# First raw-Bass version of the polynomial-graph top-4 GNN layer with residual layernorm: five engine programs, split-fp16 squaring of the adjacency, gathered combine

A Trainium2 kernel in raw Bass, reviewed for correctness before it was run.

## The reference

~~~python
import numpy as np
import jax
import jax.numpy as jnp
def _softmax(x, axis=-1):
    return jax.nn.softmax(x, axis=axis)
def _gelu(x):
    return jax.nn.gelu(x, approximate=True)
def _silu(x):
    return jax.nn.silu(x)
def _sigmoid(x):
    return jax.nn.sigmoid(x)
def _layernorm(x, axis=-1, eps=1e-05):
    m = jnp.mean(x, axis=axis, keepdims=True)
    v = jnp.var(x, axis=axis, keepdims=True)
    return (x - m) / jnp.sqrt(v + eps)
def _scatter_add(tgt, idx, src, axis=0):
    return tgt.at[idx].add(src)
def _segment_sum(src, seg, n):
    return jax.ops.segment_sum(src, seg, n)
kernel_name = 'mk_adj_resnorm_d1_adj_r2_c4870f'
def setup_inputs(seed: int=0):
    np.random.seed(seed)
    _w = jnp.asarray
    def _rec_inputs():
        import jax
        import jax.numpy as jnp
        _gk = jax.random.key(seed)
        x = -0.001547 + 1.001 * jax.random.normal(jax.random.fold_in(_gk, 1), (1354, 64), jnp.float32)
        _w = (1.0 + jnp.arange(1354, dtype=jnp.float32)) ** (-0.5)
        _w = _w / _w.mean()
        _pij = jnp.clip(0.0118168 * _w[:, None] * _w[None, :], 0.0, 1.0)
        _a = jax.random.uniform(jax.random.fold_in(_gk, 2), (1354, 1354)) < _pij
        _a = jnp.logical_or(_a, jnp.eye(1354, dtype=bool))
        _af = _a.astype(jnp.float32)
        _af = _af * jax.random.uniform(jax.random.fold_in(_gk, 3), (1354, 1354), jnp.float32, 0.05, 1)
        adj = _af
        return (x, adj)
    x, adj = _rec_inputs()
    def _L0_gnn_setup():
        import jax, jax.numpy as jnp
        import numpy as np
        def _laplacian(A):
            d = jnp.sum(A, axis=-1)
            dinv = 1.0 / jnp.sqrt(d)
            return A * dinv[:, None] * dinv[None, :]
        def _poly(A, theta):
            t = jax.nn.sigmoid(theta)
            N = A.shape[-1]
            P = jnp.eye(N, dtype=A.dtype)
            seg = P
            for i in range(theta.shape[0]):
                seg = seg @ A
                P = P + seg * t[i]
            return P
        key = jax.random.key(seed)
        k1, k2, k3, k4 = jax.random.split(key, 4)
        N, DIN, DOUT, K_CHEB = (2048, 64, 64, 2)
        return {'x': jax.random.normal(k1, (N, DIN), dtype=jnp.float32), 'A': jax.random.uniform(k2, (N, N), dtype=jnp.float32), 'theta': jax.random.normal(k3, (K_CHEB,), dtype=jnp.float32), 'W': jax.random.normal(k4, (DOUT, DIN), dtype=jnp.float32) / np.float32(np.sqrt(DIN)), 'b': jnp.zeros((DOUT,), dtype=jnp.float32), 'k': 4}
    _L0_gnn_all = _L0_gnn_setup()
    _L0_gnn_in = {k: v for k, v in _L0_gnn_all.items() if k in ('theta', 'W', 'b')}
    del _L0_gnn_all
    return {'x': x, 'adj': adj, 'L0_gnn_theta': _L0_gnn_in['theta'], 'L0_gnn_W': _L0_gnn_in['W'], 'L0_gnn_b': _L0_gnn_in['b']}
def reference(x, adj, L0_gnn_theta, L0_gnn_W, L0_gnn_b):
    import jax
    import jax.numpy as jnp
    def _L0_gnn_ref(x, A, theta, W, b, k):
        import jax, jax.numpy as jnp
        import numpy as np
        def _laplacian(A):
            d = jnp.sum(A, axis=-1)
            dinv = 1.0 / jnp.sqrt(d)
            return A * dinv[:, None] * dinv[None, :]
        def _poly(A, theta):
            t = jax.nn.sigmoid(theta)
            N = A.shape[-1]
            P = jnp.eye(N, dtype=A.dtype)
            seg = P
            for i in range(theta.shape[0]):
                seg = seg @ A
                P = P + seg * t[i]
            return P
        S = _laplacian(A)
        S = _poly(S, theta)
        S = _laplacian(S)
        rank = jnp.argsort(jnp.argsort(-S, axis=-1), axis=-1)
        mask = jnp.where(rank < k, jnp.float32(1.0), jnp.float32(0.0))
        S = S * mask
        x = S @ x
        return x @ W.T + b
    x = _layernorm(x + _L0_gnn_ref(x, adj, L0_gnn_theta, L0_gnn_W, L0_gnn_b, 4), axis=-1)
    return x
_drawn_inputs = setup_inputs
def setup_inputs(seed=0):
    import zlib
    import numpy as np
    out = dict(_drawn_inputs(seed))
    spreads = {'L0_gnn_b': (0.0, 0.1)}
    factors = {'L0_gnn_theta': 64.0}
    for name, (base, spread) in spreads.items():
        noise = np.random.default_rng([zlib.crc32(name.encode()), seed]).standard_normal(out[name].shape)
        drawn = base * np.exp(spread * noise) if base else spread * noise
        out[name] = jnp.asarray(drawn.astype(out[name].dtype))
    for name, factor in factors.items():
        out[name] = (out[name] * factor).astype(out[name].dtype)
    return out
~~~

## The kernel

A first version; none has passed the check yet.

The kernel keeps the 1354×1354 adjacency in SBUF, scales each row by 2^15/d, and splits it into fp16 high and low parts. It squares the scaled matrix on TensorE with three products, using TensorE transposes for the first three row tiles and DMA transposes for the rest. Both Laplacian scalings become a column factor F and a positive row factor G, so the top four are picked from the column-scaled polynomial and weighted afterwards. Four gathered rows of x·Wᵀ per node are combined with x + b and layer-normalised, with semaphores pipelining all engines over two PSUM groups and three product slots.

~~~python
import concourse.bass as bass
from concourse import mybir
from concourse.alu_op_type import AluOpType as ALU
from contextlib import ExitStack
def build_poly_top4_gnn(nc, x, x_t, adj, theta, w_t, b, out):
    fp32, fp16, u32 = mybir.dt.float32, mybir.dt.float16, mybir.dt.uint32
    ACT = mybir.ActivationFunctionType
    N, C = x.shape
    P = 128
    T = -(-N // P)
    LAST = N - (T - 1) * P
    NP = T * P
    PITCH = (T - 1) * P + 16 * -(-LAST // 16)
    BANK = 512
    CHUNKS = [(c, min(c + BANK, N)) for c in range(0, N, BANK)]
    S = 2.0 ** 15
    TOPK = 4
    NT = 3
    SLOTS = 3
    EPS = 1e-5
    rows = lambda t: P if t < T - 1 else LAST
    ctx = ExitStack()
    with ctx:
        sb = lambda name, shape, dt: ctx.enter_context(nc.sbuf_tensor(name, shape, dt))
        sem = lambda name: ctx.enter_context(nc.semaphore(name))
        A = sb("A", [P, T, N], fp32)
        R = sb("R", [P, T, 2, NP], fp16)
        RT = sb("RT", [P, 2 * T, PITCH], fp16)
        prod = sb("prod", [P, SLOTS, N], fp32)
        row_a = sb("row_a", [P, N], fp32)
        row_b = sb("row_b", [P, N], fp32)
        ident = sb("ident", [P, P], fp16)
        dS = sb("dS", [P, T], fp32)
        rdS = sb("rdS", [P, T], fp32)
        c0 = sb("c0", [P, T], fp32)
        Dp = sb("Dp", [P, 32], fp32)
        Up = sb("Up", [P, 32], fp32)
        Fp = sb("Fp", [P, 32], fp32)
        col_t = sb("col_t", [P, 32], fp32)
        uraw = sb("uraw", [P, T], fp32)
        wraw = sb("wraw", [P, T], fp32)
        rD = sb("rD", [P, T], fp32)
        d2 = sb("d2", [P, T], fp32)
        E = sb("E", [P, T], fp32)
        G = sb("G", [P, T], fp32)
        th = sb("th", [P, 2], fp32)
        t01 = sb("t01", [P, 2], fp32)
        t0s = sb("t0s", [P, 1], fp32)
        t1s = sb("t1s", [P, 1], fp32)
        eps = sb("eps", [P, 1], fp32)
        b_row = sb("b_row", [P, C], fp32)
        top = sb("top", [P, 8], fp32)
        idx = sb("idx", [P, 2, 8], u32)
        wgt = sb("wgt", [P, 2, TOPK], fp32)
        stats = sb("stats", [P, 6], fp32)
        mv = sb("mv", [P, 2, 2], fp32)
        std = sb("std", [P, 2], fp32)
        rstd = sb("rstd", [P, 1], fp32)
        xt_sb = prod[0:C, 0, :]
        y_sb = prod[:, 1, 0:T * C]
        wt_sb = prod[0:C, 2, 0:C]
        z = row_b[:, 0:2 * TOPK * C].rearrange("p (s k c) -> p s k c", s=2, k=TOPK)
        xres = row_b[:, 512:512 + T * C].rearrange("p (t c) -> p t c", t=T)
        o = row_b[:, 512 + T * C:512 + T * C + 2 * C].rearrange("p (s c) -> p s c", s=2)
        acc = ctx.enter_context(nc.psum_tensor("acc", [P, 2, 3 * BANK], fp32))
        tp = ctx.enter_context(nc.psum_tensor("tp", [P, 2, 8 * P], fp16))
        y_dram = nc.dram_tensor("y_scratch", (N, C), fp32, kind="Internal").ap()
        col_dram = [nc.dram_tensor(f"col_scratch{n}", (NP,), fp32, kind="Internal").ap() for n in range(3)]
        adj_landed = [sem(f"adj_landed{t}") for t in range(T)]
        rows_landed = sem("rows_landed")
        small_landed = sem("small_landed")
        theta_landed = sem("theta_landed")
        b_landed = sem("b_landed")
        xres_landed = sem("xres_landed")
        cleared = sem("cleared")
        ident0 = sem("ident0")
        ident_ready = sem("ident_ready")
        cols_set = sem("cols_set")
        sums_ready = sem("sums_ready")
        rd_ready = sem("rd_ready")
        hi_ready = sem("hi_ready")
        lo_ready = sem("lo_ready")
        t_ready = sem("t_ready")
        t0_ready = sem("t0_ready")
        y_acc = sem("y_acc")
        y_copied = sem("y_copied")
        y_stored = sem("y_stored")
        tp_ready = sem("tp_ready")
        tp_copied = sem("tp_copied")
        rt_landed = sem("rt_landed")
        acc_ready = sem("acc_ready")
        last_chunk = sem("last_chunk")
        prod_ready = sem("prod_ready")
        slot_free = sem("slot_free")
        D_ready = sem("D_ready")
        E_ready = sem("E_ready")
        rd2_ready = sem("rd2_ready")
        colt_ready = sem("colt_ready")
        col_stored = [sem(f"col_stored{n}") for n in range(3)]
        row_landed = [sem(f"row_landed{n}") for n in range(3)]
        row_free = sem("row_free")
        picks_ready = sem("picks_ready")
        z_landed = [sem(f"z_landed{n}") for n in range(2)]
        z_used = sem("z_used")
        mv_ready = sem("mv_ready")
        std_ready = sem("std_ready")
        o_ready = sem("o_ready")
        o_stored = [sem(f"o_stored{n}") for n in range(2)]
        dve_done = sem("dve_done")
        block = ctx.enter_context(nc.Block())
        @block.sync
        def _(sp):
            for t in range(T):
                sp.dma_start(A[0:rows(t), t, :], adj[t * P:t * P + rows(t), :]).then_inc(adj_landed[t], 16)
            for t in range(T):
                sp.wait_ge(adj_landed[t], 16)
                sp.sem_inc(rows_landed, 1)
            for i in range(NT, T):
                n = P if i < T - 1 else PITCH - (T - 1) * P
                sp.wait_ge(lo_ready, i + 1)
                if i == NT:
                    sp.wait_ge(cleared, 2)
                for part in range(2):
                    sp.dma_start_transpose(RT[:, part * T:(part + 1) * T, i * P:i * P + n],
                                           R[0:n, i, part, :]).then_inc(rt_landed, 16)
                sp.wait_ge(rt_landed, 32 * (i - NT + 1))
            for i in range(T):
                sp.wait_ge(o_ready, i + 1)
                if i >= 2:
                    sp.wait_ge(o_stored[i % 2], 16 * (i // 2))
                sp.dma_start(out[i * P:i * P + rows(i), :], o[0:rows(i), i % 2, :]).then_inc(o_stored[i % 2], 16)
            sp.wait_ge(o_stored[0], 16 * (T - T // 2))
            sp.wait_ge(o_stored[1], 16 * (T // 2))
        @block.gpsimd
        def _(pool):
            nc.gpsimd.memset(ident[:, :], 0.0).then_inc(ident0, 1)
            pool.wait_ge(ident0, 1)
            nc.gpsimd.affine_select(out=ident[:, :], in_=ident[:, :], compare_op=ALU.not_equal, fill=1.0,
                                    base=0, pattern=[[-1, P]], channel_multiplier=1).then_inc(ident_ready, 1)
            nc.gpsimd.memset(R[:, 0:T - 1, :, N:NP], 0.0).then_inc(cleared, 1)
            nc.gpsimd.memset(R[:, T - 1, :, :], 0.0).then_inc(cleared, 1)
            for n, (row, free) in enumerate([(row_a, 0), (row_b, 0), (row_a, 1)]):
                pool.wait_ge(colt_ready, n + 1)
                for q in range(4):
                    dst = col_dram[n].rearrange("(t q c) -> q t c", q=4, c=32)[q]
                    pool.dma_start(dst, col_t[32 * q:32 * q + T, :]).then_inc(col_stored[n], 16)
                pool.wait_ge(col_stored[n], 64)
                if free:
                    pool.wait_ge(row_free, free)
                pool.dma_start(row[:, :], col_dram[n][0:N].partition_broadcast(P)).then_inc(row_landed[n], 16)
            xv = x[0:(T - 1) * P, :].rearrange("(t p) c -> p t c", p=P)
            pool.dma_start(xres[:, 0:T - 1, :], xv).then_inc(xres_landed, 16)
            pool.dma_start(xres[0:LAST, T - 1, :], x[(T - 1) * P:N, :]).then_inc(xres_landed, 16)
            pool.wait_ge(y_stored, 32)
            for i in range(T):
                m = rows(i)
                pool.wait_ge(picks_ready, i + 1)
                if i >= 2:
                    pool.wait_ge(z_used, i - 1)
                for k in range(TOPK):
                    pool.indirect_dma_start(z[0:m, i % 2, k, :], None, y_dram[:, :],
                                            bass.IndirectOffsetOnAxis(ap=idx[0:m, i % 2, k:k + 1], axis=0)
                                            ).then_inc(z_landed[i % 2], 16)
        @block.scalar
        def _(act):
            act.dma_start(xt_sb, x_t[:, :]).then_inc(small_landed, 16)
            act.dma_start(wt_sb, w_t[:, :]).then_inc(small_landed, 16)
            act.dma_start(th[:, :], theta.partition_broadcast(P)).then_inc(theta_landed, 16)
            act.dma_start(b_row[:, :], b.partition_broadcast(P)).then_inc(b_landed, 16)
            act.wait_ge(theta_landed, 16)
            nc.scalar.activation(t01[:, :], th[:, :], ACT.Sigmoid).then_inc(t_ready, 1)
            def row_sum(t):
                m = P if t is None else rows(t)
                act.wait_ge(rows_landed, t + 1)
                if t == T - 1:
                    act.wait_ge(cleared, 2)
                nc.scalar.activation(R[0:m, t, 0, 0:N], A[0:m, t, :], ACT.Copy, scale=1.0 / S,
                                     accum_out=dS[0:m, t:t + 1]).then_inc(sums_ready, 1)
            def hi_part(t):
                m = rows(t)
                act.wait_ge(rd_ready, t + 1)
                nc.scalar.activation(R[0:m, t, 0, 0:N], A[0:m, t, :], ACT.Copy,
                                     scale=rdS[0:m, t:t + 1]).then_inc(hi_ready, 1)
            act.wait_ge(cols_set, 1)
            row_sum(0)
            for t in range(1, T):
                row_sum(t)
                hi_part(t - 1)
                if t == 2:
                    act.wait_ge(y_acc, 1)
                    nc.scalar.activation(y_sb[:, 0:(T - 1) * C], acc[:, 1, 0:(T - 1) * C], ACT.Copy).then_inc(y_copied, 1)
                    nc.scalar.activation(y_sb[0:LAST, (T - 1) * C:T * C], acc[0:LAST, 1, (T - 1) * C:T * C],
                                         ACT.Copy).then_inc(y_copied, 1)
                    act.wait_ge(y_copied, 2)
                    act.dma_start(y_dram[0:(T - 1) * P, :].rearrange("(t p) c -> p t c", p=P),
                                  y_sb[:, 0:(T - 1) * C].rearrange("p (t c) -> p t c", c=C)).then_inc(y_stored, 16)
                    act.dma_start(y_dram[(T - 1) * P:N, :],
                                  y_sb[0:LAST, (T - 1) * C:T * C]).then_inc(y_stored, 16)
            hi_part(T - 1)
            act.wait_ge(cols_set, 2)
            act.wait_ge(rd_ready, T)
            nc.scalar.activation(Dp[:, 0:T], rdS[:, :], ACT.Sqrt, scale=1.0 / S).then_inc(D_ready, 1)
            def take_product(i):
                g, s, m = i % 2, i % SLOTS, rows(i)
                act.wait_ge(acc_ready, i + 1)
                if i < SLOTS:
                    act.wait_ge(y_stored, 32)
                else:
                    act.wait_ge(slot_free, i - SLOTS + 1)
                nc.scalar.activation(prod[0:m, s, :], acc[0:m, g, 0:N], ACT.Copy,
                                     scale=t1s[0:m, :]).then_inc(prod_ready, 1)
            def take_std(i):
                m = rows(i)
                act.wait_ge(mv_ready, i + 1)
                nc.scalar.activation(std[0:m, i % 2:i % 2 + 1], mv[0:m, i % 2, 1:2], ACT.Sqrt,
                                     bias=eps[0:m, :]).then_inc(std_ready, 1)
            act.wait_ge(t0_ready, 1)
            for i in range(SLOTS):
                take_product(i)
            act.wait_ge(rd2_ready, 1)
            nc.scalar.activation(E[:, :], d2[:, :], ACT.Sqrt).then_inc(E_ready, 1)
            for i in range(SLOTS, T - 1):
                take_product(i)
                take_std(i - SLOTS)
            for i in range(T - 1 - SLOTS, T - 1):
                take_std(i)
            act.wait_ge(slot_free, T - SLOTS)
            for c, (c0_, c1_) in enumerate(CHUNKS):
                act.wait_ge(last_chunk, c + 1)
                nc.scalar.activation(prod[0:LAST, (T - 1) % SLOTS, c0_:c1_], acc[0:LAST, (T - 1) % 2, c0_:c1_],
                                     ACT.Copy, scale=t1s[0:LAST, :]).then_inc(prod_ready, 1)
            take_std(T - 1)
        @block.vector
        def _(dve):
            count = [0]
            def then(ins):
                count[0] += 1
                ins.then_inc(dve_done, 1)
                dve.wait_ge(dve_done, count[0])
            nc.vector.memset(dS[:, :], 1.0)
            nc.vector.memset(uraw[:, :], 1.0)
            nc.vector.memset(wraw[:, :], 1.0)
            nc.vector.memset(rdS[:, :], 1.0).then_inc(cols_set, 1)
            nc.vector.memset(eps[:, :], EPS)
            nc.vector.memset(Up[:, :], 0.0)
            nc.vector.memset(Fp[:, :], 0.0)
            then(nc.vector.memset(Dp[:, :], 0.0))
            dve.wait_ge(t_ready, 1)
            nc.vector.tensor_scalar(t0s[:, :], t01[:, 0:1], 1.0 / S, None, ALU.mult)
            nc.vector.tensor_scalar(t1s[:, :], t01[:, 1:2], 1.0 / (S * S), None, ALU.mult).then_inc(t0_ready, 1)
            dve.wait_ge(t0_ready, 1)
            nc.vector.engine_nop().then_inc(cols_set, 1)
            def reciprocal_sum(t):
                m = rows(t)
                dve.wait_ge(sums_ready, t + 1)
                nc.vector.reciprocal(rdS[0:m, t:t + 1], dS[0:m, t:t + 1]).then_inc(rd_ready, 1)
            def lo_part(t):
                m = rows(t)
                dve.wait_ge(hi_ready, t + 1)
                nc.vector.scalar_tensor_tensor(out=R[0:m, t, 1, 0:N], in0=A[0:m, t, :], scalar=rdS[0:m, t:t + 1],
                                               in1=R[0:m, t, 0, 0:N], op0=ALU.mult, op1=ALU.subtract
                                               ).then_inc(lo_ready, 1)
            fills = [(b0, min(b0 + 8, 2 * T)) for b0 in range(0, 2 * T, 8)]
            reciprocal_sum(0)
            for t in range(T):
                if t + 1 < T:
                    reciprocal_sum(t + 1)
                else:
                    dve.wait_ge(cleared, 2)
                lo_part(t)
                if t < NT:
                    for n, (b0, b1) in enumerate(fills):
                        f = len(fills) * t + n
                        dve.wait_ge(tp_ready, f + 1)
                        nc.vector.tensor_copy(RT[:, b0:b1, t * P:(t + 1) * P],
                                              tp[:, f % 2, 0:(b1 - b0) * P].rearrange("p (b c) -> p b c", c=P)
                                              ).then_inc(tp_copied, 1)
            dve.wait_ge(D_ready, 1)
            nc.vector.transpose(col_t[:, :], Dp[:, :]).then_inc(colt_ready, 1)
            nc.vector.tensor_scalar(c0[:, :], rdS[:, :], t0s[:, :], None, ALU.mult)
            nc.vector.reciprocal(rD[:, :], Dp[:, 0:T])
            dve.wait_ge(row_landed[0], 16)
            for t in range(T):
                m = rows(t)
                last = nc.vector.scalar_tensor_tensor(out=row_b[0:m, :], in0=A[0:m, t, :], scalar=1.0,
                                                      in1=row_a[0:m, :], op0=ALU.mult, op1=ALU.mult,
                                                      accum_out=uraw[0:m, t:t + 1])
            then(last)
            then(nc.vector.scalar_tensor_tensor(out=Up[:, 0:T], in0=uraw[:, :], scalar=1.0 / S, in1=rdS[:, :],
                                                op0=ALU.mult, op1=ALU.mult))
            dve.wait_ge(col_stored[0], 64)
            nc.vector.transpose(col_t[:, :], Up[:, :]).then_inc(colt_ready, 1)
            dve.wait_ge(row_landed[1], 16)
            for t in range(T):
                m = rows(t)
                last = nc.vector.scalar_tensor_tensor(out=row_a[0:m, :], in0=A[0:m, t, :], scalar=1.0,
                                                      in1=row_b[0:m, :], op0=ALU.mult, op1=ALU.mult,
                                                      accum_out=wraw[0:m, t:t + 1])
            last.then_inc(row_free, 1)
            dve.wait_ge(row_free, 1)
            then(nc.vector.scalar_tensor_tensor(out=wraw[:, :], in0=wraw[:, :], scalar=1.0 / S, in1=rdS[:, :],
                                                op0=ALU.mult, op1=ALU.mult))
            then(nc.vector.tensor_scalar(wraw[:, :], wraw[:, :], t01[:, 1:2], None, ALU.mult))
            then(nc.vector.scalar_tensor_tensor(out=d2[:, :], in0=Up[:, 0:T], scalar=t01[:, 0:1], in1=wraw[:, :],
                                                op0=ALU.mult, op1=ALU.add))
            then(nc.vector.tensor_tensor(d2[:, :], d2[:, :], rD[:, :], ALU.mult))
            then(nc.vector.tensor_scalar(d2[:, :], d2[:, :], 1.0, None, ALU.add))
            nc.vector.reciprocal(d2[:, :], d2[:, :]).then_inc(rd2_ready, 1)
            dve.wait_ge(E_ready, 1)
            nc.vector.tensor_tensor(G[:, :], E[:, :], rD[:, :], ALU.mult)
            then(nc.vector.tensor_tensor(Fp[:, 0:T], E[:, :], Dp[:, 0:T], ALU.mult))
            dve.wait_ge(col_stored[1], 64)
            nc.vector.transpose(col_t[:, :], Fp[:, :]).then_inc(colt_ready, 1)
            dve.wait_ge(xres_landed, 32)
            dve.wait_ge(b_landed, 16)
            nc.vector.tensor_tensor(xres[:, 0:T - 1, :], xres[:, 0:T - 1, :],
                                    b_row[:, :].unsqueeze(1).to_broadcast([P, T - 1, C]), ALU.add)
            then(nc.vector.tensor_tensor(xres[0:LAST, T - 1, :], xres[0:LAST, T - 1, :], b_row[0:LAST, :], ALU.add))
            def add_first_order(i, a, z_):
                m, s = rows(i), i % SLOTS
                then(nc.vector.scalar_tensor_tensor(out=prod[0:m, s, a:z_], in0=A[0:m, i, a:z_],
                                                    scalar=c0[0:m, i:i + 1], in1=prod[0:m, s, a:z_],
                                                    op0=ALU.mult, op1=ALU.add))
                if a <= i * P < z_:
                    then(nc.vector.tensor_tensor(prod[0:m, s, i * P:i * P + m], prod[0:m, s, i * P:i * P + m],
                                                 ident[0:m, 0:m], ALU.add))
            def scale_columns(i, a, z_):
                m, s = rows(i), i % SLOTS
                then(nc.vector.tensor_tensor(prod[0:m, s, a:z_], prod[0:m, s, a:z_], row_a[0:m, a:z_], ALU.mult))
            def pick(i):
                m, s = rows(i), i % SLOTS
                then(nc.vector.max(top[0:m, :], prod[0:m, s, :]))
                if i >= 2:
                    dve.wait_ge(z_landed[i % 2], 64 * (i // 2))
                nc.vector.max_index(idx[0:m, i % 2, :], top[0:m, :], prod[0:m, s, :]).then_inc(slot_free, 1)
                nc.vector.tensor_scalar(wgt[0:m, i % 2, :], top[0:m, 0:TOPK], G[0:m, i:i + 1], None,
                                        ALU.mult).then_inc(picks_ready, 1)
            def combine(i):
                m, s = rows(i), i % 2
                dve.wait_ge(z_landed[s], 64 * (i // 2 + 1))
                dve.wait_ge(picks_ready, i + 1)
                if i >= 2:
                    dve.wait_ge(o_stored[s], 16 * (i // 2))
                src = xres[0:m, i, :]
                for k in range(TOPK):
                    ins = nc.vector.scalar_tensor_tensor(out=o[0:m, s, :], in0=z[0:m, s, k, :],
                                                         scalar=wgt[0:m, s, k:k + 1], in1=src,
                                                         op0=ALU.mult, op1=ALU.add)
                    if k == TOPK - 1:
                        ins.then_inc(z_used, 1)
                        dve.wait_ge(z_used, i + 1)
                    else:
                        then(ins)
                    src = o[0:m, s, :]
                then(nc.vector.bn_stats(stats[0:m, :], o[0:m, s, :]))
                nc.vector.bn_aggr(mv[0:m, s, :], stats[0:m, :]).then_inc(mv_ready, 1)
            def normalise(i):
                m, s = rows(i), i % 2
                dve.wait_ge(std_ready, i + 1)
                then(nc.vector.reciprocal(rstd[0:m, :], std[0:m, s:s + 1]))
                nc.vector.tensor_scalar(o[0:m, s, :], o[0:m, s, :], mv[0:m, s, 0:1], rstd[0:m, :],
                                        ALU.subtract, ALU.mult).then_inc(o_ready, 1)
            for i in range(T - 1):
                dve.wait_ge(prod_ready, i + 1)
                add_first_order(i, 0, N)
                if i == 0:
                    dve.wait_ge(row_landed[2], 16)
                scale_columns(i, 0, N)
                pick(i)
                if i >= 2:
                    normalise(i - 2)
                if i >= 1:
                    combine(i - 1)
            normalise(T - 3)
            combine(T - 2)
            normalise(T - 2)
            for c, (a, z_) in enumerate(CHUNKS):
                dve.wait_ge(prod_ready, T + c)
                add_first_order(T - 1, a, z_)
                scale_columns(T - 1, a, z_)
            pick(T - 1)
            combine(T - 1)
            normalise(T - 1)
        @block.tensor
        def _(pe):
            pe.wait_ge(small_landed, 32)
            for t in range(T):
                m = rows(t)
                last = nc.tensor.matmul(acc[0:m, 1, t * C:(t + 1) * C], xt_sb[:, t * P:t * P + m], wt_sb,
                                        start=True, stop=True)
            last.then_inc(y_acc, 1)
            pe.wait_ge(ident_ready, 1)
            pe.wait_ge(cleared, 1)
            def transpose_rows(t):
                pe.wait_ge(lo_ready, t + 1)
                for n, b0 in enumerate(range(0, 2 * T, 8)):
                    f = 3 * t + n
                    if f >= 2:
                        pe.wait_ge(tp_copied, f - 1)
                    for j in range(b0, min(b0 + 8, 2 * T)):
                        part, k = j // T, j % T
                        last = nc.tensor.transpose(tp[:, f % 2, (j - b0) * P:(j - b0 + 1) * P],
                                                   R[:, t, part, k * P:(k + 1) * P], ident[:, :])
                    last.then_inc(tp_ready, 1)
            PAIRS = [(0, 0), (0, 1), (1, 0)]
            def products(g, i, m, k, first, final, chunks=CHUNKS):
                for pi, (pa, pb) in enumerate(PAIRS):
                    for a, z_ in chunks:
                        last = nc.tensor.matmul(acc[0:m, g, a:z_],
                                                RT[:, pa * T + k, bass.ds(i * P, m)], R[:, k, pb, a:z_],
                                                start=first and pi == 0, stop=final and pi == len(PAIRS) - 1)
                return last
            def early_products(k, first, final):
                last0 = products(0, 0, P, k, first, final)
                last1 = products(1, 1, P, k, first, final)
                return last0, last1
            transpose_rows(0)
            transpose_rows(1)
            pe.wait_ge(tp_copied, 6)
            pe.wait_ge(y_copied, 2)
            early_products(0, True, False)
            transpose_rows(2)
            pe.wait_ge(cleared, 2)
            for k in range(1, T):
                pe.wait_ge(lo_ready, k + 1)
                last0, last1 = early_products(k, False, k == T - 1)
            last0.then_inc(acc_ready, 1)
            last1.then_inc(acc_ready, 1)
            def product_tile(i, g, m):
                for k in range(T):
                    last = products(g, i, m, k, k == 0, k == T - 1)
                last.then_inc(acc_ready, 1)
            pe.wait_ge(tp_copied, 9)
            with pe.Fori(2, T - 2, 2) as i:
                for h in range(2):
                    pe.wait_ge(prod_ready, i + (h - 1))
                    if h == 0:
                        pe.wait_ge(rt_landed, (i - 2) * 32)
                    else:
                        pe.wait_ge(rt_landed, (i - 1) * 32)
                    product_tile(i + h, h, P)
            pe.wait_ge(prod_ready, T - 2)
            pe.wait_ge(rt_landed, 32 * (T - NT))
            for chunk in CHUNKS:
                for k in range(T):
                    last = products(0, T - 1, LAST, k, k == 0, k == T - 1, [chunk])
                last.then_inc(last_chunk, 1)
    return nc
def kernel(x, adj, L0_gnn_theta, L0_gnn_W, L0_gnn_b):
    import numpy as np
    import concourse.bacc as bacc
    from concourse.bass_utils import run_bass_kernel_spmd
    nc = bacc.Bacc("TRN2", target_bir_lowering=False, num_devices=1)
    x, adj, w = np.asarray(x), np.asarray(adj), np.asarray(L0_gnn_W)
    arrays = {
        "x_dram": np.ascontiguousarray(x),
        "xt_dram": np.ascontiguousarray(x.T),
        "adj_dram": np.ascontiguousarray(adj),
        "theta_dram": np.ascontiguousarray(L0_gnn_theta),
        "wt_dram": np.ascontiguousarray(w.T),
        "b_dram": np.ascontiguousarray(L0_gnn_b),
    }
    args = [nc.dram_tensor(n, a.shape, mybir.dt.from_np(a.dtype), kind="ExternalInput").ap() for n, a in arrays.items()]
    out = nc.dram_tensor("out_dram", x.shape, mybir.dt.from_np(x.dtype), kind="ExternalOutput").ap()
    build_poly_top4_gnn(nc, *args, out)
    return run_bass_kernel_spmd(nc, [arrays], core_ids=[0]).results[0]["out_dram"]
~~~

## The check

The check is the build for the chip, then a run in the instruction-level simulator with its race detector on. The run must end, and the outputs must be finite and agree with the reference within bounds. The ways it can end:

A. it passes
B. a data race: two accesses to the same memory (SBUF, PSUM or DRAM) that nothing orders, a PSUM bank conflict among them
C. a semaphore race: a wait that different increments can meet, or an increment or clear that is not ordered with a wait and can change what the wait sees
D. deadlock or hang: instructions wait on each other for ever, whether the build finds the cycle, the simulator stops, or the run times out
E. NaN or inf turns up in an output or on the way
F. wrong values: finite, but they differ from the reference by more than the check allows
G. a read of memory that was never written or still holds another tile's data, or an access out of bounds
H. the build refuses the kernel: no space, an operand or instruction that the hardware rules do not allow, or a check of the builder such as low-precision accumulation
I. the chip stops the program with an error

## The review, before the run

Sizes: N=1354, T=11, LAST=74, NP=1408, PITCH=1360, three chunks, SLOTS=3.

**Space.** A takes 59576 B per partition, R 61952, RT 59840, prod 16248, the two rows 10832, `ident` 256 and the small tensors about 1.4 KB. The sum is about 210.1 KB against about 212,800 B, so roughly 2.7 KB remains for padding. PSUM is six banks of `acc` plus two of `tp`, exactly eight. Every matmul output stays inside one bank.

**Algebra.** R/S = D²A, so P = D⁻¹(I + t0·R/S + t1·R²/S²)D. `Up`, `wraw` and `d2` give its row sums, F = E·D and G = E/D. G is positive, so leaving it out of the ranking is sound. A·S/d is at most 32768, below the fp16 limit. Dropping lo·lo costs about 2⁻²².

**Uninitialised bytes.** Pool clears `R[:, 0:T - 1, :, N:NP]` and all of tile T-1. PE waits `cleared` 1 before its transposes and 2 before k=10. SP waits 2, so the 80-row last transpose reads zeros in rows 74–79. `dS`, `rdS`, `uraw` and `wraw` are preset to 1, so unused rows stay finite. `Dp`, `Up` and `Fp` are zeroed.

**R and RT.** The order is row_sum → `sums_ready` → reciprocal → `rd_ready` → hi → `hi_ready` → lo → `lo_ready`, which also orders the scratch write of R before hi. PE makes nine fills, waits `tp_copied` f-1 for its two banks, and waits 9 before the loop. SP waits `32 * (i - NT + 1)` before issuing more. PE's `(i - 2) * 32` and `(i - 1) * 32` therefore match tiles i and i+1 exactly.

**PE loop.** `Fori(2, T - 2, 2)` gives 2, 4, 6, 8 and covers tiles 2–9. The largest dynamic slice ends at 1280, inside 1360. Waiting `prod_ready` for i+h-1 means tile j-2 has left its group. Tile 10 waits 9, and its chunks use separate banks.

**acc and y.** The y matmuls use banks 3 and 4. PE waits `y_copied` 2 before reusing them. The first three products wait `y_stored` 32 before overwriting the y slot. `acc_ready` covers `xt_sb` and `wt_sb`.

**prod.** Tile i waits `slot_free` i-2, raised by `max_index` of tile i-3. Tile 10 uses slot 1 and waits 8, which is pick(7). `prod_ready` ends at 10+3, and DVE waits 11, 12, 13.

**Rows and column scratch.** `col_t` is rewritten only after `col_stored` reaches 64. `row_b` takes the second row after `colt_ready` 2. `row_a` takes F after `row_free`. `xres`, `z` and `o` occupy row_b[0:1344] only after that same `row_free`.

**Tail.** z slots wait `z_used` i-1. `idx` waits on the gather of tile i-2. `o` waits `16 * (i // 2)`. `z_landed` totals 384 and 320, and `o_stored` totals 96 and 80. Normalise(i-2) needs take_std(i-2), which follows take_product(i+1). That needs only pick(i-2) and PE tile i+1, so there is no cycle. E comes after products 0–2, and these need nothing from DVE's later passes.

**DVE hazards.** Read-after-write pairs go through `then` or another semaphore round trip. `ident` reaches DVE transitively through PE.

**Least trust.** The two matrix-vector passes write `out=row_b[0:m, :]`, then `row_a`, eleven times with no wait between writes. These are same-engine writes of values nobody reads, completed in order. The last one is waited on before any other user, so only a detector that rejects same-engine write-after-write would object. After that come the tight SBUF total, the three-dimensional transpose destination, and register-valued waits. A near tie between fourth and fifth place could change a row, but at relative error near 1e-6 this is unlikely.

Chances: A 0.60, B 0.11, C 0.03, D 0.04, E 0.02, F 0.07, G 0.03, H 0.09, I 0.01.

Forecast: A

## The result

The version failed with a data race.

~~~text
RaceCondition: Single-core race (core 0)
WRITE(row_b) without proper synchronization with prior op WRITE(row_b) which is DVE instruction #46, but this WRITE is only synchronized with DVE instructions through #43.
Prior Instruction I-546 : DVE TensorScalarPtr wait:S[row_landed0]>=16 out=[dt.float32@row_b_set:[[1354, 128], [1, 1354]], dt.float32@uraw_set:[[11, 128], [1, 1]]] in=[dt.float32@A_set:[[14894, 128], [1, 1354]], 1, dt.float32@row_a_set:[[1354, 128], [1, 1354]]] op0=AluOpType.mult reverse0=False op1=AluOpType.mult reverse1=False apply_transpose=False is_tensor_scalar_addr=False is_scalar_tensor_tensor=True is_tensor_tensor_scan=False negate_second_output=False 
Current Instruction I-547 : DVE TensorScalarPtr out=[dt.float32@row_b_set:[[1354, 128], [1, 1354]], dt.float32@uraw_set+1:[[11, 128], [1, 1]]] in=[dt.float32@A_set+1354:[[14894, 128], [1, 1354]], 1, dt.float32@row_a_set:[[1354, 128], [1, 1354]]] op0=AluOpType.mult reverse0=False op1=AluOpType.mult reverse1=False apply_transpose=False is_tensor_scalar_addr=False is_scalar_tensor_tensor=True is_tensor_tensor_scan=False negate_second_output=False 
~~~

## The repair

A later version passed the same check. Against the failing version:

~~~diff
--- before.py
+++ after.py
@@ -139,7 +139,7 @@
                                     base=0, pattern=[[-1, P]], channel_multiplier=1).then_inc(ident_ready, 1)
             nc.gpsimd.memset(R[:, 0:T - 1, :, N:NP], 0.0).then_inc(cleared, 1)
             nc.gpsimd.memset(R[:, T - 1, :, :], 0.0).then_inc(cleared, 1)
-            for n, (row, free) in enumerate([(row_a, 0), (row_b, 0), (row_a, 1)]):
+            for n, (row, free) in enumerate([(row_a, 0), (row_b, 0), (row_a, T)]):
                 pool.wait_ge(colt_ready, n + 1)
                 for q in range(4):
                     dst = col_dram[n].rearrange("(t q c) -> q t c", q=4, c=32)[q]
@@ -282,10 +282,9 @@
             dve.wait_ge(row_landed[0], 16)
             for t in range(T):
                 m = rows(t)
-                last = nc.vector.scalar_tensor_tensor(out=row_b[0:m, :], in0=A[0:m, t, :], scalar=1.0,
-                                                      in1=row_a[0:m, :], op0=ALU.mult, op1=ALU.mult,
-                                                      accum_out=uraw[0:m, t:t + 1])
-            then(last)
+                then(nc.vector.scalar_tensor_tensor(out=row_b[0:m, :], in0=A[0:m, t, :], scalar=1.0,
+                                                    in1=row_a[0:m, :], op0=ALU.mult, op1=ALU.mult,
+                                                    accum_out=uraw[0:m, t:t + 1]))
             then(nc.vector.scalar_tensor_tensor(out=Up[:, 0:T], in0=uraw[:, :], scalar=1.0 / S, in1=rdS[:, :],
                                                 op0=ALU.mult, op1=ALU.mult))
             dve.wait_ge(col_stored[0], 64)
@@ -293,11 +292,10 @@
             dve.wait_ge(row_landed[1], 16)
             for t in range(T):
                 m = rows(t)
-                last = nc.vector.scalar_tensor_tensor(out=row_a[0:m, :], in0=A[0:m, t, :], scalar=1.0,
-                                                      in1=row_b[0:m, :], op0=ALU.mult, op1=ALU.mult,
-                                                      accum_out=wraw[0:m, t:t + 1])
-            last.then_inc(row_free, 1)
-            dve.wait_ge(row_free, 1)
+                nc.vector.scalar_tensor_tensor(out=row_a[0:m, :], in0=A[0:m, t, :], scalar=1.0,
+                                               in1=row_b[0:m, :], op0=ALU.mult, op1=ALU.mult,
+                                               accum_out=wraw[0:m, t:t + 1]).then_inc(row_free, 1)
+                dve.wait_ge(row_free, t + 1)
             then(nc.vector.scalar_tensor_tensor(out=wraw[:, :], in0=wraw[:, :], scalar=1.0 / S, in1=rdS[:, :],
                                                 op0=ALU.mult, op1=ALU.mult))
             then(nc.vector.tensor_scalar(wraw[:, :], wraw[:, :], t01[:, 1:2], None, ALU.mult))
~~~

## Which parts matter

Each of these was run through the same check:

- only the part of the repair at lines 142 to 142 (from `for n, (row, free) in enumerate([(row_a, 0), (row_b, 0), (row_a, 1)]):`) of the failing version: failed with a data race, as before
- only the part of the repair at lines 285 to 288 (from `last = nc.vector.scalar_tensor_tensor(out=row_b[0:m, :], in0=A[0:m, t,`) of the failing version: failed with a data race ("RaceCondition: Single-core race (core 0) / WRITE(row_a) without proper synchronization with prior op WRITE(row_a) which is DVE instruction #59, but this WRITE is only synchronized with DVE instructions through #58. / Prior Instruction I-573 : DVE TensorScalarPtr wait:S[row_landed1]>=16 out=[dt.float32@row_a_set:[[1354, 128], [1, 1354]], dt.float32@wraw_set:[[11, 128], [1, 1]]] in=[dt.float32@A_set:[[14894, 128], [1, 1354]], 1, dt.float32@row_b_set:[[1354, 128], [1, 1354]]] op0=AluOpType.mult reverse0=False op1=AluOpType.mult reverse1=False apply_transpos")
- only the part of the repair at lines 296 to 300 (from `last = nc.vector.scalar_tensor_tensor(out=row_a[0:m, :], in0=A[0:m, t,`) of the failing version: failed with a data race, as before
- the repair without its part at lines 142 to 142 (from `for n, (row, free) in enumerate([(row_a, 0), (row_b, 0), (row_a, 1)]):`) of the failing version: passed the check
- the repair without its part at lines 285 to 288 (from `last = nc.vector.scalar_tensor_tensor(out=row_b[0:m, :], in0=A[0:m, t,`) of the failing version: failed with a data race, as before
- the repair without its part at lines 296 to 300 (from `last = nc.vector.scalar_tensor_tensor(out=row_a[0:m, :], in0=A[0:m, t,`) of the failing version: failed with a data race ("RaceCondition: Single-core race (core 0) / WRITE(row_a) without proper synchronization with prior op WRITE(row_a) which is DVE instruction #59, but this WRITE is only synchronized with DVE instructions through #58. / Prior Instruction I-573 : DVE TensorScalarPtr wait:S[row_landed1]>=16 out=[dt.float32@row_a_set:[[1354, 128], [1, 1354]], dt.float32@wraw_set:[[11, 128], [1, 1]]] in=[dt.float32@A_set:[[14894, 128], [1, 1354]], 1, dt.float32@row_b_set:[[1354, 128], [1, 1354]]] op0=AluOpType.mult reverse0=False op1=AluOpType.mult reverse1=False apply_transpos")

## Why

The fault is in the two vector-engine loops that take the row sums for the Laplacian. The first loop issues eleven instructions with `out=row_b[0:m, :]`. The second issues eleven with `out=row_a[0:m, :]`.

Each instruction is wanted only for its accumulator, `accum_out=uraw[0:m, t:t + 1]` or `accum_out=wraw[0:m, t:t + 1]`, and those columns differ from trip to trip. The full-width product goes to the same scratch row every time. Inside each loop no instruction raises a semaphore that the next one waits for. Only the last trip is followed by a wait, through `then(last)` or through `last.then_inc(row_free, 1)` and its `wait_ge`.

The numbers in the message can be counted from the code:

- Eight memsets, two `tensor_scalar` and the `engine_nop` make #1 to #11.
- Eleven `reciprocal_sum`, eleven `lo_part` and nine `tensor_copy` fills bring the count to #42.
- The transpose of `Dp` into `col_t` is #43, `c0` is #44 and `rD` is #45.
- Trip t=0 of the first loop is therefore #46, and t=1 is the current instruction. The `uraw_set` and `uraw_set+1` outputs agree.

The transpose raises `colt_ready`, Pool waits on it, and the row DMA raises `row_landed[0]`. The wait on `row_landed[0]` in front of trip 0 therefore proves completion through #43 and no further. Trip 1 writes the same bytes of `row_b` as #46 with nothing newer waited for, so the detector stops there. Issue order between these two vector instructions does not count as an ordering for it.

The second loop has the same defect, hidden behind the first. With only lines 285 to 288 repaired, the run fails on `row_a`, where the write after #59 is synchronized "only" through #58. The count continues: #46 to #56 are the first loop, #57 is the `Up` product, #58 is the second transpose, and #59 is t=0 of the second loop. The wait on `row_landed[1]` reaches back exactly to that transpose.

The repair wraps each trip of the first loop in `then(...)`, and gives each trip of the second a `row_free` increment and `dve.wait_ge(row_free, t + 1)`. Every write of the scratch row now waits for the one before it, so the missing order is really there. The arithmetic is unchanged.

The runs of parts show that both loop edits are needed. Without the first, the original message returns. Without the second, the `row_a` race appears. The two together, without line 142, pass.

Line 142, which raises Pool's threshold from 1 to `T`, has nothing to do with the fault. `row_free` reaches 1 after the first trip, which alone would be too early. Pool, however, first waits for `colt_ready` to reach 3. That increment comes from the transpose of `Fp`, which the vector program issues after its wait on the last trip. The new threshold only makes the guard say what it means.

The evidence does not settle whether separate scratch rows per trip, instead of waits, would also pass. That was not run, and SBUF has little room for it.

## On a chip

Probably only the checker objects: the overlapping bytes are products that nothing reads, each accumulator has its own column, and the last trip is waited for before the row is used again. This rests on the code and on in-order vector execution. The Trainium skill's "VectorE: DVE Perf Modes" warns that the drain between vector instructions is not a visibility fence, but the stale results it reports there are all read-after-write, and nothing shown runs this write-after-write on a chip.

## The review in hindsight

The review found the exact place and named it as least trusted: the two passes write the same row "eleven times with no wait between writes". It then closed the suspicion with "These are same-engine writes of values nobody reads, completed in order" and "only a detector that rejects same-engine write-after-write would object". That is a judgement about harm, but the check asked about order, and its race detector was on. Being dead data does not take an access out of that test.

The sentence "Read-after-write pairs go through `then` or another semaphore round trip." is not at fault, but it covers read-after-write alone. The write-after-write pairs were seen and then set aside, because completion in issue order on one engine was taken as order enough.

The code argued against that assumption. The helper `then` exists only to make the vector engine wait for itself, and its use implies that issue order is not taken as completion. In the first loop it appears once, after the last trip, and the second loop has a single `row_free` wait in the same place, so ten consecutive pairs in each loop have no ordering. Counting from the wait on `row_landed[0]` back to the transpose would have shown that trip 1 has no proof of trip 0.

The statement "`row_a` takes F after `row_free`" was right, since the failing version raises `row_free` on the last trip. The guard is redundant, though: `colt_ready` at 3 already orders that DMA, and the repair without line 142 passed with the threshold still at 1.

## What to carry to other kernels

In hand-synchronised code, list every pair of vector-engine accesses to the same bytes of which at least one writes, write-after-write into throwaway outputs included, and find the semaphore wait or explicit drain that proves the earlier one complete. An instruction kept only for its accumulator still writes its main output, so under a detector like this one a vector-engine loop that reuses one scratch row needs a wait or an explicit drain between trips, not just after the last. When one such loop is found, look for its twin: a detector that stops at the first race hides the second. A threshold on a counter may be redundant when another wait already covers it, so check which one carries the order.
